# A change to a kernel

A Trainium2 kernel in Tile for eight cores. Each change is traced through the code before it is run; then its result is given, and at the end why.

## The inputs

From the reference program:

~~~python
kernel_name = 'mk_vit_tower_cls_d1_tok_img1024_r4_7347ae'
~~~

The reference program's inputs, by name, type and shape, before any split over the cores:

~~~text
x: bfloat16 [16, 3, 112, 112]
cls_tok: bfloat16 [1, 1, 256]
L0_tok_W: bfloat16 [256, 768]
L0_attn_Wq: bfloat16 [256, 256]
L0_attn_bq: bfloat16 [256]
L0_attn_Wk: bfloat16 [256, 256]
L0_attn_bk: bfloat16 [256]
L0_attn_Wv: bfloat16 [256, 256]
L0_attn_bv: bfloat16 [256]
L0_attn_Wo: bfloat16 [256, 256]
L0_attn_bo: bfloat16 [256]
L0_ffn_gate_w: bfloat16 [16, 256]
L0_ffn_w_gate: bfloat16 [16, 256, 128]
L0_ffn_w_up: bfloat16 [16, 256, 128]
L0_ffn_w_down: bfloat16 [16, 128, 256]
L0_ffn_ws_gate: bfloat16 [256, 128]
L0_ffn_ws_up: bfloat16 [256, 128]
L0_ffn_ws_down: bfloat16 [128, 256]
~~~

## The kernel

This version passes the check below.

~~~python
import numpy as np
import ml_dtypes
import concourse.bass as bass
import concourse.tile as tile
from concourse import mybir
BF = mybir.dt.bfloat16
F32 = mybir.dt.float32
U32 = mybir.dt.uint32
ACTF = mybir.ActivationFunctionType
ALU = mybir.AluOpType
AX = mybir.AxisListType
ET = mybir.EngineType
NB = 50
T = 100
def input_shard_spec():
    return {"x": (("core_a", "core_b", "hbm"), None, None, None)}
def _tables():
    inv = 1.0 / 10000.0 ** (np.arange(0, 16, 2, dtype=np.float32) / 16)
    pos = np.arange(NB).astype(np.float32)
    ang = inv[:, None] * pos[None, :]
    cos, sin = np.cos(ang), np.sin(ang)
    c16 = np.concatenate([cos, cos], 0)
    s16 = np.concatenate([-sin, sin], 0)
    tq = np.tile(np.concatenate([c16, s16], 0), (4, 1))
    tc_ = np.tile(c16, (8, 1))
    ts_ = np.tile(s16, (8, 1))
    r = np.arange(128) % 64
    n = np.arange(NB)
    m1 = np.where((n[None, :] > r[:, None]) & (r[:, None] < NB), -1e30, 0.0)
    m2 = np.where((r[:, None] > n[None, :]) & (r[:, None] < NB), -1e30, 0.0)
    return np.concatenate([tq, tc_, ts_, np.tile(m1, (1, 4)), np.tile(m2, (1, 4))], 1).astype(ml_dtypes.bfloat16)
def kernel(tc, ins, outs):
    nc = tc.nc
    x, out = ins["x"], outs[0]
    consts = nc.inline_tensor(_tables(), name="ctab")
    sel_np = np.zeros((16, 16, 128), np.float32)
    for e in range(16):
        sel_np[e, e, :] = 1.0
    sel_d = nc.inline_tensor(sel_np.reshape(16, 2048).astype(ml_dtypes.bfloat16), name="csel")
    blk_np = np.zeros((4, 400), np.float32)
    for c in range(4):
        blk_np[c, c * 100:(c + 1) * 100] = 1.0
    blk_d = nc.inline_tensor(blk_np.astype(ml_dtypes.bfloat16), name="cblk")
    with (
        tc.tile_pool(name="sb", bufs=1) as sb,
        tc.tile_pool(name="wk", bufs=3) as wk,
        tc.tile_pool(name="ps", bufs=1, space=bass.MemoryType.PSUM) as ps,
        tc.manual_schedule(engines={ET.PE, ET.DVE, ET.Activation, ET.Pool, ET.SP}),
    ):
        mm = nc.tensor.matmul
        def bank(b, shape, name, dt=F32):
            return ps.tile(shape, dt, name=name, offset=2048 * b)
        Wr = sb.tile([128, 2, 768], BF, name="Wr")
        X = sb.tile([97, 1600], BF, name="X")
        WT = sb.tile([97, 8, 256], BF, name="WT")
        Wp = sb.tile([128, 2, 8, 96], BF, name="Wp")
        ident = sb.tile([128, 128], BF, name="ident")
        onesb = sb.tile([128, 128], BF, name="onesb")
        zer = sb.tile([128, 512], BF, name="zer")
        Wa = sb.tile([128, 4, 2, 256], BF, name="Wa")
        cst = sb.tile([128, 550], BF, name="cst")
        tie = sb.tile([128, 16], F32, name="tie")
        bqk = sb.tile([4, 2, 64], BF, name="bqk")
        brow = sb.tile([128, 2, 256], BF, name="brow")
        blk = sb.tile([128, 400], BF, name="blk")
        bE = sb.tile([128, 3, 4, 32], BF, name="bE")
        eps = sb.tile([128, 1], F32, name="eps")
        every = sb.tile([T, 8, 256], BF, name="every")
        mine = [sb.tile([T, 128], BF, name="mine%d" % i) for i in range(2)]
        V1 = sb.tile([128, 16, 17], BF, name="V1")
        at = [sb.tile([64, 2, 128], BF, name="at%d" % k) for k in range(2)]
        nc.vector.memset(zer[:], 0.0)
        nc.vector.memset(onesb[:], 1.0)
        nc.vector.memset(X[0:96].rearrange("p (b f) -> p b f", b=2)[:, :, 0:16], 0.0)
        x96 = X[96:97].rearrange("p (t q) -> p q t", q=16)[:, 7]
        nc.vector.memset(x96, 0.0)
        nc.vector.memset(x96.rearrange("p (b t) -> p b t", b=2)[:, :, 0:1], 1.0)
        nc.vector.memset(bE[:], 0.0)
        nc.vector.memset(brow[:], 0.0)
        nc.vector.memset(blk[:], 0.0)
        nc.vector.memset(eps[:], 1e-5)
        nc.vector.memset(V1[:, :, 16:17], 1.0)
        for e in range(16):
            nc.vector.memset(tie[:, e:e + 1], 0.5 - e * 2.0 ** -22)
        nc.scalar.preload_act_table_set("natural_log_exp_and_others")
        nc.sync.dma_start(out=Wr[:], in_=ins["L0_tok_W"][:, :].rearrange("(c p) d -> p c d", p=128))
        def xload(eng, c, g):
            src = x[:, c, :, 8 * g:8 * g + 104].rearrange("b (nh p) w -> p b nh w", p=16)
            dst = X[c * 32 + g:c * 32 + 32:2].rearrange("p (b f) -> p b f", b=2)[:, :, 16:800].rearrange(
                "p b (nh w) -> p b nh w", w=112)[:, :, :, 0:104]
            for b in range(2):
                eng.dma_start(out=dst[:, b], in_=src[:, b])
        xload(nc.gpsimd, 0, 1)
        nc.gpsimd.affine_select(out=ident[:], in_=onesb[:], pattern=[[-1, 128]], compare_op=ALU.is_equal,
                                fill=0.0, base=0, channel_multiplier=1)
        for c in range(3):
            xload(nc.sync, c, 0)
        for c in range(1, 3):
            xload(nc.gpsimd, c, 1)
        nc.gpsimd.dma_start(out=WT[96:97, 7, :], in_=ins["cls_tok"][0, :, :])
        for i, n in ((1, "bk"), (0, "bq")):
            nc.gpsimd.dma_start(out=bqk[:, i, :].rearrange("c (s r) -> c s r", r=16),
                                in_=ins["L0_attn_" + n][:].rearrange("(s c r) -> c s r", c=4, r=16))
        nc.gpsimd.dma_start(out=blk[0:4], in_=blk_d[:, :])
        for i, n in enumerate(["bv", "bo"]):
            nc.gpsimd.dma_start(out=brow[0:1, i, :], in_=ins["L0_attn_" + n][:].rearrange("(o d) -> o d", o=1))
        for i, n in ((1, "Wk"), (0, "Wq"), (2, "Wv"), (3, "Wo")):
            nc.sync.dma_start(out=Wa[:, i], in_=ins["L0_attn_" + n][:, :].rearrange("(c p) d -> p c d", p=128))
        nc.sync.dma_start(out=cst[:], in_=consts[:, :])
        gwr = sb.tile([16, 256], BF, name="gwr")
        nc.sync.dma_start(out=gwr[:], in_=ins["L0_ffn_gate_w"][:, :])
        wg = sb.tile([128, 17, 2, 128], BF, name="wg")
        wu = sb.tile([128, 17, 2, 128], BF, name="wu")
        wd = sb.tile([128, 17, 256], BF, name="wd")
        for dst, n in ((wg, "gate"), (wu, "up")):
            nc.sync.dma_start(out=dst[:, 16], in_=ins["L0_ffn_ws_" + n][:, :].rearrange("(p k) m -> p k m", k=2))
        for q in range(2):
            es = slice(8 * q, 8 * q + 8)
            for dst, n in ((wg, "gate"), (wu, "up")):
                nc.sync.dma_start(
                    out=dst[:, es].rearrange("p e k m -> p e (k m)"),
                    in_=ins["L0_ffn_w_" + n][es].rearrange("e (p k) m -> p e (k m)", k=2))
        nc.sync.dma_start(out=wd[:, 16], in_=ins["L0_ffn_ws_down"][:, :])
        sel = sb.tile([16, 16, 128], BF, name="sel")
        nc.sync.dma_start(out=sel[:].rearrange("k e m -> k (e m)"), in_=sel_d[:, :])
        for q in range(2):
            es = slice(8 * q, 8 * q + 8)
            nc.sync.dma_start(out=wd[:, es], in_=ins["L0_ffn_w_down"][es].rearrange("e m h -> m e h"))
        def warm(dst, n, cols=512):
            for _ in range(n):
                mm(dst[:, 0:cols], zer[:, 0:128], zer[:, 0:cols], start=True, stop=True, skip_group_check=True)
        H = bank(7, [T, 256], "H")
        dm = bank(5, [128, 512], "dm")
        warm(dm[:], 7)
        for qh in range(2):
            for c in range(2):
                (nc.scalar.copy if qh else nc.vector.tensor_copy)(Wp[:, c, 4 * qh:4 * qh + 4],
                   Wr[:, c, :].rearrange("k (cpg q) -> k q cpg", q=8)[:, 4 * qh:4 * qh + 4])
        for qp in range(4):
            wtp = bank(qp, [128, 2, 256], "wtp%d" % qp, BF)
            for q2 in range(2):
                q = 2 * qp + q2
                for c in range(2):
                    nc.tensor.transpose(wtp[0:96, q2, c * 128:(c + 1) * 128], Wp[:, c, q, :], ident[:])
            (nc.scalar.copy if qp % 2 else nc.vector.tensor_copy)(WT[0:96, 2 * qp:2 * qp + 2], wtp[0:96])
        warm(dm[:], 2)
        for c in range(2):
            mm(dm[32 * c:32 * c + 32, 0:16], X[32 * c:32 * c + 32, 0:32], X[32 * c:32 * c + 32, 0:16], start=True, stop=True,
               skip_group_check=True)
        for q in range(8):
            kp = 97 if q == 7 else 96
            mm(H[:], X[0:kp].rearrange("p (t q) -> p q t", q=16)[:, q], WT[0:kp, q, :], start=(q == 0), stop=False,
               skip_group_check=True)
        WaT = sb.tile([128, 4, 2, 256], BF, name="WaT")
        def wat(i, b):
            pt = bank(b, [128, 2, 256], "wat%d" % i, BF)
            for k in range(2):
                for c in range(2):
                    dst = pt[:, k, c * 128:(c + 1) * 128]
                    if i < 2:
                        dst = pt[:, k].rearrange("p (c s r) -> p s c r", s=4, r=16)[:, 2 * c:2 * c + 2]
                    nc.tensor.transpose(dst, Wa[:, i, c, k * 128:(k + 1) * 128], ident[:])
            return pt
        def layernorm(name, mid=lambda: None):
            st = wk.tile([T, 6], F32, name="st" + name)
            nc.vector.bn_stats(out=st[:], in_=H[:])
            mv = wk.tile([T, 2], F32, name="mv" + name)
            nc.vector.bn_aggr(out=mv[:], in_=st[:])
            ve = wk.tile([T, 1], F32, name="ve" + name)
            nc.scalar.activation(ve[:], mv[:, 1:2], ACTF.Ln, bias=eps[0:T])
            rs = wk.tile([T, 1], F32, name="rs" + name)
            nc.scalar.activation(rs[:], ve[:], ACTF.Exp, scale=-0.5)
            mid()
            hn = wk.tile([T, 256], BF, name="hn" + name)
            nc.vector.tensor_scalar(out=hn[:], in0=H[:], scalar1=mv[:, 0:1], scalar2=rs[:],
                                    op0=ALU.subtract, op1=ALU.mult)
            return hn
        pK = wat(1, 4)
        pQ = wat(0, 5)
        pV = wat(2, 2)
        pO = wat(3, 3)
        gT = sb.tile([128, 2, 16], BF, name="gT")
        gp = bank(1, [128, 2, 16], "gp", BF)
        for k in range(2):
            nc.tensor.transpose(gp[:, k], gwr[:].rearrange("e (p k) -> e k p", k=2)[:, k], ident[0:16, 0:16])
        WE = sb.tile([128, 3, 2, 16, 32], BF, name="WE")
        def extend(dst, src, which, eng):
            d2 = dst.rearrange("p h (o r) -> p h o r", o=2)
            rep2 = lambda a, n: a.unsqueeze(2).to_broadcast([dst.shape[0], dst.shape[1], 2, n])
            if which == 0:
                eng(dst[:, :, 16:24], src[:, :, 8:16])
                eng(dst[:, :, 24:32], src[:, :, 0:8])
            elif which == 1:
                eng(dst[:, :, 16:32], src[:, :, 0:16])
            else:
                eng(d2[:, :, :, 0:8], rep2(src[:, :, 8:16], 8))
                eng(d2[:, :, :, 8:16], rep2(src[:, :, 0:8], 8))
        for w, srci in ((1, 1), (2, 1), (0, 0)):
            bsrc = bqk[:, srci, :].rearrange("o (h r) -> o h r", r=16)
            if w < 2:
                nc.gpsimd.tensor_copy(bE[0:4, w, :, 0:16], bsrc)
            extend(bE[0:4, w], bsrc, w, nc.gpsimd.tensor_copy)
        wev = lambda w: WE[:, w].rearrange("p k h r -> p (k h) r")
        def wload(w, pt):
            nc.scalar.copy(WE[:, w, :, :, 0:16], pt[:].rearrange("p k (h r) -> p k h r", r=16))
        wload(1, pK)
        hn1 = layernorm("1", mid=lambda: extend(wev(1), wev(1), 1, nc.vector.tensor_copy))
        extend(wev(2), wev(1), 2, nc.vector.tensor_copy)
        wload(0, pQ)
        extend(wev(0), wev(0), 0, nc.gpsimd.tensor_copy)
        nc.scalar.copy(gT[:], gp[:])
        nc.scalar.copy(WaT[:, 2], pV[:])
        pk0 = bank(0, [128, 512], "pk0")
        pk1 = bank(1, [128, 512], "pk1")
        pq = bank(5, [128, 512], "pq")
        pv = bank(4, [128, 256], "pv")
        def bias(dst, w):
            mm(dst[:, 0:400], bE[:, w].rearrange("o h r -> o (h r)"), blk[:], start=True, stop=False,
               skip_group_check=True)
        bias(pk0, 1)
        hnT = sb.tile([128, 2, T], BF, name="hnT")
        tp = bank(6, [128, 2, T], "tp1", BF)
        for k in range(2):
            nc.tensor.transpose(tp[:, k], hn1[:, k * 128:(k + 1) * 128], ident[0:T, 0:T])
        nc.vector.tensor_copy(hnT[:], tp[:])
        nc.vector.tensor_copy(WaT[:, 3], pO[:])
        bias(pk1, 2)
        def proj(dst, w):
            for c4 in range(4):
                for k in range(2):
                    mm(dst[:, c4 * T:(c4 + 1) * T], WE[:, w, k, 4 * c4:4 * c4 + 4].rearrange("p h r -> p (h r)"),
                       hnT[:, k, :], start=False, stop=(k == 1), skip_group_check=True)
        proj(pk0, 1)
        proj(pk1, 2)
        bias(pq, 0)
        proj(pq, 0)
        mm(pv[:], onesb[:], brow[:, 0, :], start=True, stop=False, skip_group_check=True)
        for b in range(2):
            for k in range(2):
                mm(pv[64 * b:64 * b + NB], hnT[:, k, b * NB:(b + 1) * NB], WaT[:, 2, k, :],
                   start=False, stop=(k == 1), skip_group_check=True)
        tab = lambda i: cst[:, i * NB:(i + 1) * NB].unsqueeze(1).to_broadcast([128, 8, NB])
        v8 = lambda a: a.rearrange("p (c t) -> p c t", t=NB)
        qc = sb.tile([128, 400], BF, name="qc")
        qT = sb.tile([128, 400], BF, name="qT")
        kC = sb.tile([128, 400], BF, name="kC")
        kS = sb.tile([128, 400], BF, name="kS")
        nc.vector.tensor_tensor(out=v8(kC[:]), in0=v8(pk0[:, 0:400]), in1=tab(1), op=ALU.mult)
        nc.vector.tensor_tensor(out=v8(kS[:]), in0=v8(pk1[:, 0:400]), in1=tab(2), op=ALU.mult)
        nc.scalar.copy(qc[:], pq[:, 0:400])
        nc.vector.tensor_tensor(out=v8(qT[:]), in0=v8(qc[:]), in1=tab(0), op=ALU.mult)
        nc.scalar.copy(V1[:, :, 0:16], pv[:].rearrange("p (h r) -> p h r", r=16))
        m1, m2 = cst[:, 150:350], cst[:, 350:550]
        def masked(b, name, m):
            t = bank(b, [128, 256], name)
            mm(t[:, 0:200], ident[:], m, start=True, stop=False, skip_group_check=True)
            return t
        def scores(sc, kq):
            for kk in (kC, kS):
                for c4 in range(4):
                    for s, t in sc:
                        for b in range(2):
                            c0 = c4 * T + b * NB
                            kx = kk[32 * s:32 * s + 32, c0:c0 + NB]
                            qx = qT[32 * s:32 * s + 32, c0:c0 + NB]
                            mm(t[64 * b:64 * b + NB, c4 * NB:c4 * NB + NB], kx if kq else qx, qx if kq else kx,
                               start=False, stop=False, skip_group_check=True)
        def rowmax(t):
            mx = wk.tile([128, 4], BF, name="mx", bufs=4)
            nc.vector.tensor_reduce(out=mx[:], in_=t[:, 0:200].rearrange("p (c j) -> p c j", c=4),
                                    axis=AX.X, op=ALU.max, negate=True)
            return mx
        def submax(t, mx):
            for c4 in range(4):
                for b in range(2):
                    pp = slice(64 * b, 64 * b + NB)
                    mm(t[pp, c4 * NB:c4 * NB + NB], mx[pp, c4:c4 + 1].to_broadcast([NB, NB]),
                       ident[pp, 64 * b:64 * b + NB], start=False, stop=True, skip_group_check=True)
        S = [masked(2, "S0", m1), masked(3, "S1", m1)]
        ST = [masked(6, "ST0", m2)]
        mm(H[:], onesb[:, 0:T], brow[:, 1, :], start=False, stop=False, skip_group_check=True)
        S.append(masked(0, "S2", m1))
        S.append(masked(1, "S3", m1))
        ST.append(masked(5, "ST1", m2))
        ST.append(masked(4, "ST2", m2))
        scores(list(enumerate(S)), False)
        scores(list(enumerate(ST)), True)
        mx = [rowmax(t) for t in S]
        ST.append(masked(2, "ST3", m2))
        scores([(3, ST[3])], True)
        po = [bank(0, [64, 2, 512], "po0"), bank(5, [64, 2, 512], "po1")]
        Es = []
        for s in range(4):
            E = sb.tile([128, 4, NB], BF, name="E%d" % s)
            Es.append(E)
        def pvs(s):
            for c4 in range(4):
                for b in range(2):
                    o = (4 * (s % 2) + c4) * 17
                    pp = slice(64 * b, 64 * b + NB)
                    mm(po[s // 2][0:NB, b, o:o + 17], Es[s][pp, c4, :], V1[pp, 4 * s + c4, :],
                       start=True, stop=True, skip_group_check=True)
        submax(ST[0], mx[0])
        submax(ST[1], mx[1])
        for s in range(4):
            nc.scalar.activation(Es[s][:], ST[s][:, 0:200].rearrange("p (c j) -> p c j", c=4), ACTF.Exp, scale=0.25)
        submax(ST[2], mx[2])
        pvs(0)
        submax(ST[3], mx[3])
        pvs(1)
        atT = sb.tile([128, 2, T], BF, name="atT")
        wz = bank(4, [128, 512], "wz")
        tp2 = [bank(3, [128, T], "tp2a", BF), bank(2, [128, T], "tp2b", BF)]
        for k in range(2):
            p3 = po[k][0:NB, :, 0:136].rearrange("p b (h c) -> p b h c", c=17)
            rec = wk.tile([64, 2, 8, 1], F32, name="rec")
            nc.vector.reciprocal(rec[0:NB], p3[:, :, :, 16:17])
            nc.vector.tensor_tensor(out=at[k][0:NB].rearrange("p b (h r) -> p b h r", r=16), in0=p3[:, :, :, 0:16],
                                    in1=rec[0:NB].to_broadcast([NB, 2, 8, 16]), op=ALU.mult)
            if k == 0:
                pvs(2)
                pvs(3)
                warm(wz[:], 1)
            for b in range(2):
                nc.tensor.transpose(tp2[k][:, b * NB:(b + 1) * NB], at[k][0:NB, b, :], ident[0:NB, 0:NB])
            nc.vector.tensor_copy(atT[:, k], tp2[k][:])
        for k in range(2):
            mm(H[:], atT[:, k, :], WaT[:, 3, k, :], start=False, stop=False, skip_group_check=True)
        uS = [bank(4, [128, 100], "gS"), bank(5, [128, 100], "uS")]
        warm(wz[:], 5)
        hres = sb.tile([T, 128], F32, name="hres")
        hn2 = layernorm("2")
        nc.scalar.preload_act_table_set("silu_and_others")
        nc.scalar.copy(hres[:], H[:, 128:256])
        xT = sb.tile([128, 2, T], BF, name="xT")
        tp3 = bank(6, [128, 2, T], "tp3", BF)
        for k in range(2):
            nc.tensor.transpose(tp3[:, k], hn2[:].rearrange("t (p k) -> t k p", k=2)[:, k], ident[0:T, 0:T])
        nc.vector.tensor_copy(xT[:], tp3[:])
        lg = bank(6, [T, 16], "lg", F32)
        for k in range(2):
            mm(lg[:], xT[:, k], gT[:, k, :], start=(k == 0), stop=(k == 1))
        th = wk.tile([T, 16], F32, name="th")
        nc.scalar.activation(th[:], lg[:], ACTF.Tanh, scale=0.5)
        sg = wk.tile([T, 16], F32, name="sg")
        nc.vector.scalar_tensor_tensor(out=sg[:], in0=th[:], scalar=0.5, in1=tie[0:T], op0=ALU.mult, op1=ALU.add)
        t8 = wk.tile([T, 8], F32, name="t8")
        nc.vector.max(out=t8[:], in_=sg[:])
        rw = wk.tile([T, 16], BF, name="rw")
        def router_tail():
            ws = wk.tile([T, 16], F32, name="ws")
            sm = wk.tile([T, 1], F32, name="sm")
            nc.vector.tensor_scalar(out=sm[:], in0=t8[:, 0:1], scalar1=t8[:, 1:2], scalar2=1e-20, op0=ALU.add,
                                    op1=ALU.add)
            nc.vector.scalar_tensor_tensor(out=ws[:], in0=sg[:], scalar=t8[:, 1:2], in1=sg[:], op0=ALU.is_ge,
                                           op1=ALU.mult)
            rsm = wk.tile([T, 1], F32, name="rsm")
            nc.vector.reciprocal(rsm[:], sm[:])
            nc.vector.tensor_scalar(out=rw[:], in0=ws[:], scalar1=rsm[:], scalar2=2.5, op0=ALU.mult, op1=ALU.mult)
        rT = sb.tile([16, T], BF, name="rT")
        def gateup(es, gu, mid=None):
            for w, dst in zip((wg, wu), gu):
                if mid is not None and w is wu:
                    mid()
                for j, e in enumerate(es):
                    for k in range(2):
                        mm(dst[:, j * T:(j + 1) * T], w[:, e, k, :], xT[:, k], start=(k == 0), stop=(k == 1),
                           skip_group_check=True)
        def silu(gu, es):
            n = len(es) * T
            sl = wk.tile([128, 400], BF, name="sl")
            nc.scalar.activation(sl[:, 0:n], gu[0][:, 0:n], ACTF.Silu)
            return sl
        def up(sl, gu, es):
            n = len(es) * T
            hT = wk.tile([128, 400], BF, name="hT", bufs=6)
            nc.vector.tensor_tensor(out=hT[:, 0:n], in0=sl[:, 0:n], in1=gu[1][:, 0:n], op=ALU.mult)
            return hT
        def weights(es, b):
            rbp = bank(b, [128, 400], "rbp%d" % es[0])
            for j, e in enumerate(es):
                mm(rbp[:, j * T:(j + 1) * T], sel[:, e, :], rT[:], start=True, stop=True)
            return rbp
        def wcopy(rbp):
            rb = wk.tile([128, 400], BF, name="rb", bufs=4)
            nc.scalar.copy(rb[:], rbp[:])
            return rb
        def scaled(hT, rb, es):
            n = len(es) * T
            h2 = wk.tile([128, 400], BF, name="h2", bufs=5)
            nc.vector.tensor_tensor(out=h2[:, 0:n], in0=hT[:, 0:n], in1=rb, op=ALU.mult)
            return h2
        M1 = []
        def down(half, h2, es, first=False, last=False):
            if half and first:
                M1.append(bank(4, [T, 128], "M1"))
            dst = M1[0][:] if half else H[:, 0:128]
            for j, e in enumerate(es):
                mm(dst, h2[:, j * T:(j + 1) * T], wd[:, e, 128 * half:128 * half + 128],
                   start=(half == 1 and first and j == 0), stop=(last and j == len(es) - 1), skip_group_check=True)
        gS, gA, gB, gC, gD, gE = [16], [0, 1, 2, 3], [4, 5, 6, 7], [8, 9, 10, 11], [12, 13], [14, 15]
        gateup(gS, uS)
        sS = silu(uS, gS)
        router_tail()
        hS = up(sS, uS, gS)
        uA = [bank(2, [128, 400], "gA"), bank(3, [128, 400], "uA")]
        gateup(gA, uA)
        sA = silu(uA, gA)
        hA = up(sA, uA, gA)
        uB = [bank(0, [128, 400], "gB"), bank(1, [128, 400], "uB")]
        gateup(gB, uB)
        sB = silu(uB, gB)
        uC = [bank(4, [128, 400], "gC"), bank(5, [128, 400], "uC")]
        rtp = bank(6, [16, T], "rtp", BF)
        gateup(gC, uC, mid=lambda: nc.tensor.transpose(rtp[:], rw[:], ident[0:T, 0:T]))
        sC = silu(uC, gC)
        nc.vector.tensor_copy(rT[:], rtp[:])
        hB = up(sB, uB, gB)
        down(0, hS, gS)
        pA = weights(gA, 6)
        dD = bank(2, [128, 400], "guD")
        uD = [dD[:, 0:200], dD[:, 200:400]]
        gateup(gD, uD)
        rbA = wcopy(pA)
        rA = scaled(hA, rbA[:], gA)
        pB = weights(gB, 0)
        rbB = wcopy(pB)
        hC = up(sC, uC, gC)
        rB = scaled(hB, rbB[:], gB)
        dE = bank(3, [128, 400], "guE")
        uE = [dE[:, 0:200], dE[:, 200:400]]
        gateup(gE, uE)
        sD = silu(uD, gD)
        hD = up(sD, uD, gD)
        pC = weights(gC, 1)
        rbC = wcopy(pC)
        rC = scaled(hC, rbC[:], gC)
        pDE = weights(gD + gE, 6)
        sE = silu(uE, gE)
        hE = up(sE, uE, gE)
        rbD = wcopy(pDE)
        rD = scaled(hD, rbD[:, 0:2 * T], gD)
        rE = scaled(hE, rbD[:, 2 * T:4 * T], gE)
        down(0, rA, gA)
        down(0, rB, gB)
        down(1, hS, gS, first=True)
        down(1, rA, gA)
        down(1, rB, gB)
        down(0, rC, gC)
        down(0, rD, gD)
        down(0, rE, gE, last=True)
        nc.vector.tensor_copy(mine[0][:], H[:, 0:128])
        down(1, rC, gC)
        down(1, rD, gD)
        down(1, rE, gE, last=True)
        nc.vector.tensor_tensor(out=mine[1][:], in0=M1[0][:], in1=hres[:], op=ALU.add)
        with tc.collective(replica_groups=[list(range(8))], shared_outs=[every[:]], sems=2) as cc:
            for i in range(2):
                cc.remote_dma_broadcast_einops(every[:, :, 128 * i:128 * i + 128], mine[i][:], remote_sem=cc.sems[i],
                                               repeat="R p f -> S p R f")
            for i in range(2):
                cc.wait_inc(cc.sems[i], 16, acquire=[every[:, :, 128 * i:128 * i + 128]])
        nc.sync.dma_start(out=out[:, :, :].rearrange("(r b) t f -> (b t) r f", b=2), in_=every[:])
~~~

## The check

Each version is built for the chip and then run in the instruction-level simulator with its race detector on. The run must end, and the outputs must be finite and agree with the reference within bounds. A version can fail by a data race, a semaphore race, a deadlock, NaN or inf, wrong values, a read of memory that it has not written, or a refusal by the build. The simulator fills memory that was never written with NaN and refuses most reads of bytes that still belong to an earlier tile. Tile gives a tile its slot at its first write; tiles of one tag take their slots in the order in which the code first writes them, while other ready work may be reordered; a deadlock over slots is found when the kernel is built.

## Change 1, to the kernel above

~~~diff
--- before.py
+++ after.py
@@ -129,7 +129,8 @@
         def warm(dst, n, cols=512):
             for _ in range(n):
                 mm(dst[:, 0:cols], zer[:, 0:128], zer[:, 0:cols], start=True, stop=True, skip_group_check=True)
-        H = bank(7, [T, 256], "H")
+        Hb = bank(7, [128, 512], "H")
+        H = Hb[0:T, 0:256]
         dm = bank(5, [128, 512], "dm")
         warm(dm[:], 7)
         for qh in range(2):
@@ -225,6 +226,8 @@
         nc.vector.tensor_copy(hnT[:], tp[:])
         nc.vector.tensor_copy(WaT[:, 3], pO[:])
         bias(pk1, 2)
+        bias(pq, 0)
+        mm(pv[:], onesb[:], brow[:, 0, :], start=True, stop=False, skip_group_check=True)
         def proj(dst, w):
             for c4 in range(4):
                 for k in range(2):
@@ -232,9 +235,7 @@
                        hnT[:, k, :], start=False, stop=(k == 1), skip_group_check=True)
         proj(pk0, 1)
         proj(pk1, 2)
-        bias(pq, 0)
         proj(pq, 0)
-        mm(pv[:], onesb[:], brow[:, 0, :], start=True, stop=False, skip_group_check=True)
         for b in range(2):
             for k in range(2):
                 mm(pv[64 * b:64 * b + NB], hnT[:, k, b * NB:(b + 1) * NB], WaT[:, 2, k, :],
@@ -251,8 +252,8 @@
         nc.vector.tensor_tensor(out=v8(qT[:]), in0=v8(qc[:]), in1=tab(0), op=ALU.mult)
         nc.scalar.copy(V1[:, :, 0:16], pv[:].rearrange("p (h r) -> p h r", r=16))
         m1, m2 = cst[:, 150:350], cst[:, 350:550]
-        def masked(b, name, m):
-            t = bank(b, [128, 256], name)
+        def masked(b, name, m, t=None):
+            t = bank(b, [128, 256], name) if t is None else t
             mm(t[:, 0:200], ident[:], m, start=True, stop=False, skip_group_check=True)
             return t
         def scores(sc, kq):
@@ -276,22 +277,23 @@
                     pp = slice(64 * b, 64 * b + NB)
                     mm(t[pp, c4 * NB:c4 * NB + NB], mx[pp, c4:c4 + 1].to_broadcast([NB, NB]),
                        ident[pp, 64 * b:64 * b + NB], start=False, stop=True, skip_group_check=True)
-        S = [masked(2, "S0", m1), masked(3, "S1", m1)]
+        S = [masked(0, "S0", m1)]
         ST = [masked(6, "ST0", m2)]
         mm(H[:], onesb[:, 0:T], brow[:, 1, :], start=False, stop=False, skip_group_check=True)
-        S.append(masked(0, "S2", m1))
-        S.append(masked(1, "S3", m1))
-        ST.append(masked(5, "ST1", m2))
-        ST.append(masked(4, "ST2", m2))
+        ST3 = masked(7, "ST3", m2, Hb[:, 256:512])
+        for s in (2, 3, 1):
+            S.append(masked(s, "S%d" % s, m1))
+        S = [S[0], S[3], S[1], S[2]]
+        ST += [masked(5, "ST1", m2), masked(4, "ST2", m2), ST3]
         scores(list(enumerate(S)), False)
         scores(list(enumerate(ST)), True)
         mx = [rowmax(t) for t in S]
-        ST.append(masked(2, "ST3", m2))
-        scores([(3, ST[3])], True)
-        po = [bank(0, [64, 2, 512], "po0"), bank(5, [64, 2, 512], "po1")]
+        po = [bank(0, [64, 2, 512], "po0"), bank(2, [64, 2, 512], "po1")]
         Es = []
-        for s in range(4):
+        def expo(s):
+            submax(ST[s], mx[s])
             E = sb.tile([128, 4, NB], BF, name="E%d" % s)
+            nc.scalar.activation(E[:], ST[s][:, 0:200].rearrange("p (c j) -> p c j", c=4), ACTF.Exp, scale=0.25)
             Es.append(E)
         def pvs(s):
             for c4 in range(4):
@@ -300,23 +302,19 @@
                     pp = slice(64 * b, 64 * b + NB)
                     mm(po[s // 2][0:NB, b, o:o + 17], Es[s][pp, c4, :], V1[pp, 4 * s + c4, :],
                        start=True, stop=True, skip_group_check=True)
-        submax(ST[0], mx[0])
-        submax(ST[1], mx[1])
-        for s in range(4):
-            nc.scalar.activation(Es[s][:], ST[s][:, 0:200].rearrange("p (c j) -> p c j", c=4), ACTF.Exp, scale=0.25)
-        submax(ST[2], mx[2])
+        expo(0)
+        expo(1)
+        expo(2)
         pvs(0)
-        submax(ST[3], mx[3])
+        expo(3)
         pvs(1)
         atT = sb.tile([128, 2, T], BF, name="atT")
         wz = bank(4, [128, 512], "wz")
-        tp2 = [bank(3, [128, T], "tp2a", BF), bank(2, [128, T], "tp2b", BF)]
+        tp2 = [bank(5, [128, T], "tp2a", BF), bank(6, [128, T], "tp2b", BF)]
         for k in range(2):
             p3 = po[k][0:NB, :, 0:136].rearrange("p b (h c) -> p b h c", c=17)
-            rec = wk.tile([64, 2, 8, 1], F32, name="rec")
-            nc.vector.reciprocal(rec[0:NB], p3[:, :, :, 16:17])
             nc.vector.tensor_tensor(out=at[k][0:NB].rearrange("p b (h r) -> p b h r", r=16), in0=p3[:, :, :, 0:16],
-                                    in1=rec[0:NB].to_broadcast([NB, 2, 8, 16]), op=ALU.mult)
+                                    in1=p3[:, :, :, 16:17].to_broadcast([NB, 2, 8, 16]), op=ALU.divide)
             if k == 0:
                 pvs(2)
                 pvs(3)
~~~

### Trace

1. Hunks in order.
   - H becomes `Hb = bank(7, [128, 512], "H")` with `H = Hb[0:T, 0:256]`; bank 7 is now wholly one tile.
   - `bias(pq, 0)` and the `pv` bias matmul move ahead of `proj(pk0, 1)` (banks 5 and 4).
   - `masked` gains an optional target `t`.
   - Score banks: S0..S3 in 0, 1, 2, 3; ST0 in 6, ST1 in 5, ST2 in 4, ST3 in `Hb[:, 256:512]` (bank 7). `po1` moves from bank 5 to bank 2.
   - `expo(s)` joins submax, the tile E and the Exp.
   - `tp2` moves to banks 5 and 6; the reciprocal into `rec` goes, and one DVE divide replaces it.

2. View of H. `H[:]`, `H[:, 0:128]` and `H[:, 128:256]` now index a slice. The code already indexes slices this way: `uD = [dD[:, 0:200], dD[:, 200:400]]` is later used as `gu[0][:, 0:n]`. Shape [100, 256] fp32 is 1024 bytes, and ST3's part is the other 1024 bytes of the 2048-byte bank. No bytes overlap: ST3 uses columns 256 to 455.

3. Moved bias matmuls. Does `pq` reach bank 5 too early? Bank 5 held `pQ`, read by `wload(0, pQ)`; bank 4 held `pK`, read by `wload(1, pK)`. Both ACT copies are traced earlier and wait on nothing that PE issues after these biases. `bE[:, 0]` comes from its memset and the Pool copies in the `for w, srci` loop, and `brow` from its memset and DMAs. The start=True of `pq` still precedes `proj(pq, 0)`, and the `pv` bias still precedes its projections. Tile supplies the waits, and since both copies wait on nothing that PE issues after these biases, this placement adds no cycle.

4. List order. Trip s=2 appends S2, s=3 appends S3, s=1 appends S1, giving [S0, S2, S3, S1]. `S = [S0, S[3], S[1], S[2]]` with the old list is [S0, S1, S2, S3]. ST becomes [ST0, ST1, ST2, ST3]. `enumerate` therefore pairs each with the right 32-partition slice of kC, kS and qT.

5. Bank reuse. `po0` is [64, 2, 512] fp32, 4096 bytes, banks 0 and 1; the last readers there are rowmax of S0 and S1. `po1` takes banks 2 and 3, read last by rowmax of S2 and S3. PE issues expo(0), expo(1), expo(2), pvs(0), expo(3), pvs(1): each submax needs an `mx` already traced on DVE, and each pvs needs its E from ACT. `wz` in bank 4 follows E2, `tp2a` in bank 5 follows E1, and `tp2b` in bank 6 follows E0. Later, gS at bank 4 follows PE's own writes of `wz`, and uS at 5, tp3 at 6 and gA/uA at 2/3 follow the readers of `tp2a`, `tp2b` and `po1`. No circular wait appears.

6. Bank 7 collisions. ACT reads ST3 for E3 while PE later writes H in the same bank. Both are views of the single tile `Hb`, so Tile's tracking of accesses to one bank of one tensor keeps ACT and PE apart. The race suspicion does not hold.

7. Written-bits in bank 7, run by hand.
   - Patch embedding: q=0 has `start=(q == 0)` true, so it clears bank 7 and sets bits for columns 0 to 255; q=1..7 accumulate the tokens.
   - `mm(H[:], onesb[:, 0:T], brow[:, 1, :], start=False, ...)` adds the output bias. H now holds tokens plus bias.
   - Next, `ST3 = masked(7, "ST3", m2, Hb[:, 256:512])` issues `mm(t[:, 0:200], ident[:], m, start=True, ...)` over 128 partitions.

   The Trainium skill's PSUM page states that a `first_mm` matmul clears the bits of the whole 2 KiB bank on every quadrant it writes, without clearing data. Here all four quadrants are written, so the bits of H columns 0 to 255 become clear; only columns 256 to 455 are set again.

8. Does something set the H bits again before the sum matters? The scores and submax matmuls into ST3 write columns 256 to 455 only. No matmul names H until `mm(H[:], atT[:, k, :], WaT[:, 3, k, :], start=False, ...)`. At k=0 the bits are clear, so all 256 columns are overwritten with the first half of the attention product; at k=1 the second half is added. The residual tokens and the bias `bo` are gone. Before the change no start=True touched bank 7 between the embedding and this point.

9. Consequence. `layernorm("2")` reads H with only the attention output, `hres` copies columns 128 to 255 of it, and `mine[0]` takes columns 0 to 127 plus the experts. The missing residual is a main term of nearly every output element, far beyond rounding. PE completes matmuls in program order, so the loss occurs on every schedule.

10. The divide. `in0=p3[:, :, :, 0:16]` and `in1=p3[:, :, :, 16:17].to_broadcast(...)` are both views of `po[k]`, in PSUM. The same PSUM page says that a VectorE instruction takes at most one tensor input from PSUM and that a second is read as zeros without an error. The old `rec` in SBUF obeyed this. On silicon the quotient would be a division by zero, earlier than step 8's loss. Whether the builder refuses the pair, or the simulator models the zeros, is not shown in the printed lines. If it reads both operands properly, the divide equals the old reciprocal and multiply: the divisor is the sum from the ones column of V1, positive for each of the 50 rows.

11. Weighing. The divide is a second fault, possible as a refusal or as inf, but it depends on unseen checks. The cleared bits of bank 7 follow from the stated PSUM rule, which the simulator tracks, and raise no error. The forecast is finite but wrong outputs, with a build refusal over the two PSUM inputs as the main alternative.

Verdict before the run: it gives wrong values (chance of passing: 7 in 100).

### Result

The version was refused by the build.

~~~text
AssertionError: tensor_tensor: in0 and in1 cannot both be in PSUM; an instruction reads at most one non-scalar input from PSUM (copy one to SBUF first)
~~~

## Trying a fix

Step 10 found the refusal: `in0` and `in1` of the divide are both views of `po[k]`, so the sums need an SBUF copy. No other `tensor_tensor` has the pair. Steps 7 to 9 found a second fault, mended too: ST3's start=True clears H's bits in bank 7.

~~~diff
--- before.py
+++ after.py
@@ -134,4 +134,5 @@
         dm = bank(5, [128, 512], "dm")
         warm(dm[:], 7)
+        warm(Hb[:], 1)
         for qh in range(2):
             for c in range(2):
@@ -151,5 +152,5 @@
         for q in range(8):
             kp = 97 if q == 7 else 96
-            mm(H[:], X[0:kp].rearrange("p (t q) -> p q t", q=16)[:, q], WT[0:kp, q, :], start=(q == 0), stop=False,
+            mm(H[:], X[0:kp].rearrange("p (t q) -> p q t", q=16)[:, q], WT[0:kp, q, :], start=False, stop=False,
                skip_group_check=True)
         WaT = sb.tile([128, 4, 2, 256], BF, name="WaT")
@@ -254,6 +255,7 @@
         m1, m2 = cst[:, 150:350], cst[:, 350:550]
         def masked(b, name, m, t=None):
-            t = bank(b, [128, 256], name) if t is None else t
-            mm(t[:, 0:200], ident[:], m, start=True, stop=False, skip_group_check=True)
+            own = t is None
+            t = bank(b, [128, 256], name) if own else t
+            mm(t[:, 0:200], ident[:], m, start=own, stop=False, skip_group_check=True)
             return t
         def scores(sc, kq):
@@ -314,6 +316,8 @@
         for k in range(2):
             p3 = po[k][0:NB, :, 0:136].rearrange("p b (h c) -> p b h c", c=17)
+            den = wk.tile([64, 2, 8, 1], F32, name="den")
+            nc.vector.tensor_copy(den[0:NB], p3[:, :, :, 16:17])
             nc.vector.tensor_tensor(out=at[k][0:NB].rearrange("p b (h r) -> p b h r", r=16), in0=p3[:, :, :, 0:16],
-                                    in1=p3[:, :, :, 16:17].to_broadcast([NB, 2, 8, 16]), op=ALU.divide)
+                                    in1=den[0:NB].to_broadcast([NB, 2, 8, 16]), op=ALU.divide)
             if k == 0:
                 pvs(2)
~~~

The divide now reads one PSUM tensor and one SBUF tensor. One zero matmul clears bank 7, then writes zeros and sets bits over 128 partitions and 512 columns; embedding and ST3 mask add to zeros, so H keeps its residual. `den` needs 64 bytes per partition in each of three buffers, where `rec` stood. Remaining risks are the divide operation itself and PE and ACT sharing bank 7 through `Hb`; both look small. Chance of passing: 83 in 100.

The patched version stopped with an error in the simulator.

~~~text
concourse.bass_interp.WorkerFailure: Worker process crashed during simulation: 1 (exit code 1), 2 (exit code 1), 3 (exit code 1), 4 (exit code 1), 5 (exit code 1), 6 (exit code 1), 7 (exit code 1), 8 (exit code 1)
Worker 1 raised NotImplementedError: DVE TensorTensor wait:S[DVE_88]>=46 out=[dt.bfloat16@at0_124_set:[[256, 50], [1, 256]]] in=[dt.float32@po0_499_set:[[1024, 50], [512, 2], [17, 8], [1, 16]], dt.float32@den_561_set:[[16, 50], [1, 16], [0, 16]]] op=AluOpType.divide  update:S[DVE_88]++1 layer=timed_kernel: divide has no VectorE implementation on trn2 (neuron-cc rejects it); use GpSimd
(The other workers' errors are in this exception's `raised`, and on stderr.)
~~~

### A second try, on top of the first

The first refusal is gone: the instruction now reads `po0` from PSUM and `den` from SBUF. The first repair fell short by keeping `op=ALU.divide`, which change 1 brought in. The message says that divide has no VectorE implementation on trn2. All eight workers stopped; the text printed is worker 1's. It suggests GpSimd, but by the Trainium skill's PSUM page GpSimd cannot touch PSUM, where `p3` lies, so moving the divide would need a further copy of the numerators. The same quotient comes from a reciprocal of the sums written to `den`, then a multiply. The copy simply becomes that reciprocal, so the count of vector instructions stays at two per `k`. This is the only `ALU.divide` in the code, and the kernel above ran this reciprocal and multiply.

~~~diff
--- before.py
+++ after.py
@@ -317,7 +317,7 @@
             p3 = po[k][0:NB, :, 0:136].rearrange("p b (h c) -> p b h c", c=17)
             den = wk.tile([64, 2, 8, 1], F32, name="den")
-            nc.vector.tensor_copy(den[0:NB], p3[:, :, :, 16:17])
+            nc.vector.reciprocal(den[0:NB], p3[:, :, :, 16:17])
             nc.vector.tensor_tensor(out=at[k][0:NB].rearrange("p b (h r) -> p b h r", r=16), in0=p3[:, :, :, 0:16],
-                                    in1=den[0:NB].to_broadcast([NB, 2, 8, 16]), op=ALU.divide)
+                                    in1=den[0:NB].to_broadcast([NB, 2, 8, 16]), op=ALU.mult)
             if k == 0:
                 pvs(2)
~~~

Both operations are the ones that passed before change 1, with one PSUM input each, so this refusal has no line left to rest on. The run should get past the attention output. What it then tests for the first time is the bank 7 repair: zeros and bits over the whole bank, then only accumulation. The remaining risk lies there, and in the moved score banks, `po1` and `tp2`, which the trace found ordered. Chance of passing: 89 in 100.

The patched version passed the check.

The run confirms the reciprocal and multiply with the bank 7 repair, as one program that was not run on a chip. It cures the fault, giving up the single divide and adding one zero matmul to `Hb`; none of the three bank 7 hunks was tested alone. "Two per `k`" omits the `atT` copy, the third. "For the first time" holds only for the later H matmuls and for the comparison of values: PE issues the zero matmul, the embedding and ST3's mask before `pvs(0)`, which the stopped divide needed, so these had already executed in the first patched run. That run also proved wrong the first try's words that the risk of the divide looked small.

## Why change 1 failed

The deciding rule stands in the message and in the Trainium skill's PSUM page: a VectorE instruction takes at most one tensor input from PSUM. Broadcasting `p3[:, :, :, 16:17]` does not turn it into a pointer scalar. Before the change, `rec` in SBUF kept the multiply within this rule.

The first patched run showed a second fault in the same line, whatever memory its operands lie in: by that run's message, VectorE on trn2 has no divide. A quotient there is a reciprocal followed by a multiply, as the kernel before the change had it.

On a chip. The build refuses this version, so no program exists and nothing reaches a chip.

The trace in hindsight. Step 11 went wrong. Step 10 found the pair, cited the rule and named refusal, but left open that the simulator might read both operands. Step 11 then called the fault dependent on "unseen checks" and ranked a numerical fault first. The rule's stated exceptions, pointer scalars and the match-value pairs, do not cover this instruction, so refusal deserved to be the leading forecast. Step 10 also took for granted that `op=ALU.divide` exists on VectorE, so its forecast of a division by zero on silicon does not hold; the first try named the operation as a risk but kept it.

Steps 7 and 8 describe a real further fault by the PSUM page's zero-region rule: the `start=True` of ST3's mask clears H's bits, so the next H matmul overwrites the residual. No run showed it. The patched version lacks it: `warm(Hb[:], 1)` writes zeros and sets the bits over the whole of bank 7, and the embedding and ST3's mask then only add, the mask through `start=own`.

To carry over. When a change fuses VectorE steps and drops an SBUF intermediate, trace each tensor operand back to its pool and count the PSUM ones, and ask whether the engine has the new operation at all. Where the build may check a broken operand rule, rank the refusal ahead of a numerical fault, since a build refusal comes before a run.
